# A change to a kernel

A Trainium2 kernel in raw Bass. Each change is traced through the code before it is run; then its result is given, and at the end why.

## The inputs

From the reference program:

~~~python
kernel_name = 'mk_conv_preact_d2_conv_nchw256_f6e5a5'
~~~

The reference program's inputs, by name, type and shape:

~~~text
x: float32 [1, 256, 96, 96]
L0_conv_Wq: float32 [256, 256]
L0_conv_bq: float32 [256]
L0_conv_Wk: float32 [256, 256]
L0_conv_bk: float32 [256]
L0_conv_Wv: float32 [256, 256]
L0_conv_bv: float32 [256]
L1_conv_Wc: float32 [256, 256]
L1_conv_bc: float32 [256]
L1_conv_Woff: float32 [4, 2, 256]
L1_conv_boff: float32 [4, 2]
L1_conv_Wwt: float32 [4, 256]
L1_conv_bwt: float32 [4]
~~~

## The kernel

This version passes the check below. Parts that the changes do not touch are left out, as marked.

~~~python
import itertools
from contextlib import ExitStack
import numpy as np
import concourse.bass as bass
from concourse import mybir
F32 = mybir.dt.float32
BF16 = mybir.dt.bfloat16
F32R = mybir.dt.float32r
U32 = mybir.dt.uint32
ALU = mybir.AluOpType
ACT = mybir.ActivationFunctionType
AX_X = mybir.AxisListType.X
ds = bass.ds
P = 128
C, H, W = 256, 96, 96
HW = H * W
CB = C // P
NT = HW // P
# ... lines 19 to 21 left out
HEADS = 4
NFLOW = 3 * HEADS
NPROJ = C + NFLOW
LEVELS = 255.0
ROUND = 1.5 * 2.0 ** 23
CHUNK = 512
NCH = HW // CHUNK
# ... lines 29 to 96 left out
def build(nc, x, WqT, bq, WvT, bv, WpT, bp, out):
# ... lines 98 to 100 left out
    out_c = out.rearrange("a (t p) h w -> p (a t) (h w)", p=P)
    table = nc.dram_tensor("table", (HW + W, 2 * C), F32, kind="Internal").ap()
    with ExitStack() as ctx:
        def sb(name, shape, dt=F32):
            return ctx.enter_context(nc.sbuf_tensor(name, shape, dt))
        def sem(name):
            return ctx.enter_context(nc.semaphore(name))
        ps = ctx.enter_context(nc.psum_tensor("ps", [P, 8, CHUNK], F32))
        xs = sb("xs", [P, CB, HW])
        ident = sb("ident", [P, P])
# ... lines 111 to 138 left out
        with ExitStack() as c0:
# ... lines 140 to 149 left out
            early = sb0("early", [P, 4 * C])
# ... lines 151 to 160 left out
            with ExitStack() as c1:
# ... lines 162 to 213 left out
                with nc.Block(no_gpsimd_drain=True) as block:
                    @block.sync
                    def _(sp):
                        for t in range(CB):
                            first = 0
                            for i, n in enumerate(PIECES[t]):
                                here = slice(first * CHUNK, (first + n) * CHUNK)
                                sp.dma_start(xs[:, t, here], x_c[t][:, here]).then_inc(x_landed[t][i], 16)
                                first += n
                            if t == 0:
                                sp.dma_start(group[:, :], k_["group"]).then_inc(c_landed, 16)
                                sp.dma_start(wv[:, :, :], WvT.rearrange("(t p) n -> p t n", p=P)).then_inc(w_landed, 16)
                                sp.dma_start(column("bvp"), bv).then_inc(w_landed, 16)
                        sp.dma_start(ana[:, :, :], k_["ana"].bitcast(BF16)).then_inc(ana_landed, 16)
                        sp.dma_start(identb[:, :], k_["identb"].bitcast(BF16)).then_inc(bq_landed, 16)
                        sp.dma_start(wq[:, :, :], WqT.rearrange("(t p) n -> p t n", p=P)).then_inc(bq_landed, 16)
                        sp.dma_start(wp[:, :, :], WpT.rearrange("(t p) n -> p t n", p=P)).then_inc(bq_landed, 16)
                        sp.dma_start(pick, k_["pick"].bitcast(BF16)).then_inc(bq_landed, 16)
                        for r in range(3):
                            sp.dma_start(bq3[r:r + 1, :], bq.rearrange("(a n) -> a n", a=1)).then_inc(bq_landed, 16)
                        sp.dma_start(column("eye3")[0:3, :], k_["ident"][0:3, 0:3]).then_inc(bq_landed, 16)
                        sp.dma_start(ident[:, :], k_["ident"]).then_inc(bq_landed, 16)
                        sp.dma_start(sel, k_["sel"]).then_inc(sel_landed, 16)
                        sp.wait_ge(bq_landed, 16 * 9)
                        sp.wait_ge(ana_landed, 16)
                    @block.vector
                    def _(dve):
# ... lines 241 to 246 left out
                        def chunk_stats(t):
                            j = 0
                            for i, n in enumerate(PIECES[t]):
                                dve.wait_ge(x_landed[t][i], 16)
                                for _ in range(n):
                                    V.bn_stats(stats[:, t, j, :], xs[:, t, j * CHUNK:(j + 1) * CHUNK]).then_inc(stats_done, 1)
# ... lines 253 to 373 left out
                    def _(act):
                        S = nc.scalar
# ... lines 376 to 414 left out
                        def two_steps(t, pair):
                            nxt = (t, pair + 1) if pair + 1 < half else (t + 1, 0)
                            for u in range(2):
                                act.wait_ge(abs_free, t * NQ + 2 * pair + u + CB * NQ + 1)
# ... lines 419 to 428 left out
                    def _(pe):
                        T = nc.tensor
# ... lines 431 to 479 left out
                        def v_quarter(n, chunk, i):
                            if i == 0:
                                pe.wait_ge(v_free, n + 2)
                            h, kb = i // 2, i % 2
# ... lines 484 to 514 left out
            with ExitStack() as c3:
                SLOTS = 3
                stage_all = sb0("stage", [P, SLOTS, 4 * C])
                stage = [[stage_all[:, i, h * 2 * C:(h + 1) * 2 * C].rearrange("p (a c) -> p a c", a=2) for h in range(2)]
                         for i in range(SLOTS)]
                stats = sb0("stats1", [P, CB, NCH, 6])
                ones_row = sb0("ones_row", [P, P])
                bias_row = sb0("bias_row", [P, NPROJ])
                grid = sb0("grid", [P, NT, NFLOW])
# ... lines 524 to 526 left out
                LAG = 4
# ... lines 528 to 546 left out
                parts_ready = sem("parts_ready")
# ... lines 548 to 566 left out
                stored = [sem(f"stored{i}") for i in range(SLOTS)]
# ... lines 568 to 570 left out
                LATE_V = EARLY_V + STEP_V
# ... lines 572 to 575 left out
                def sb3(name, shape, dt=F32):
                    return c3.enter_context(nc.sbuf_tensor(name, shape, dt))
                QUAD = 4 * C
                FLOWS = slice(C, C + 2 * HEADS)
                HEADS_COLS = slice(C, NPROJ)
                PAIRS = NT // 2
                BY_HEAD = ((3, 3, 2, 2), (3, 2, 2, 2), (3, 3, 3, 3), (3, 3, 3, 2))
                def kind(t):
                    return t % 2 + (2 if t >= NT - 2 else 0)
                ON_DVE = [[(k, q) for k in range(HEADS) for q in range(n[k])] for n in BY_HEAD]
                ON_PE = [[(k, q) for k in range(HEADS) for q in range(4) if (k, q) not in mine] for mine in ON_DVE]
                ND = [len(mine) for mine in ON_DVE]
                NP = [len(mine) for mine in ON_PE]
                HALF = 5
                TURNS = []
                for t in range(NT + 1):
                    rest = [(t - 1, n) for n in range(HALF, ND[kind(t - 1)])] if t > 0 else []
                    first = [(t, n) for n in range(HALF)] if t < NT else []
                    both = itertools.zip_longest(rest, first)
                    TURNS.append([a for two in both for a in two if a is not None])
                PLACE = {a: i for i, a in enumerate(itertools.chain(*TURNS))}
                SIZES = [1, 3, 8] + [12] * 5
                MOST = max(SIZES)
                FIRST = [sum(SIZES[:g]) for g in range(len(SIZES))]
                assert sum(SIZES) == NT
                GROUP_OF = [g for g, n in enumerate(SIZES) for _ in range(n)]
                UP_FRONT = 3
                FLOWS_AHEAD = 20
                weights = sb3("weights", [P, NT, HEADS, 4])
                wsum = sb3("wsum", [P, NT])
                index = sb3("index", [P, NT, HEADS], U32)
                wps = sb3("wps", [P, CB, NPROJ])
                mg_wide = sb3("mg_wide", [P, CB, P])
                first_x = late_first[:, :].rearrange("p (c n) -> p c n", c=CB)
                bias = sb3("bias", [P, C])
                pos = sb3("pos", [P, MOST, NFLOW])
                low = sb3("low", [P, MOST, 2 * HEADS])
                base = sb3("base", [P, MOST, 2 * HEADS])
                off = sb3("off", [P, MOST, 2 * HEADS])
                row = sb3("row", [P, MOST, HEADS])
                tent = sb3("tent", [P, 2, MOST, 2 * HEADS])
                top = sb3("top", [P, MOST])
                expo = sb3("expo", [P, MOST, HEADS])
                total = sb3("total", [P, MOST])
                share = sb3("share", [P, MOST])
# ... lines 621 to 650 stand in the diff
                sample = [pick_mask[:, 0:CB * 2 * P].rearrange("p (c n) -> p c n", c=CB), sb3("sample1", [P, CB, 2 * P])[:, :, :]]
                grid_landed = sem("grid_landed")
                mean1_in = sem("mean1_in")
                mean1_out = sem("mean1_out")
                var1_in = sem("var1_in")
# ... lines 656 to 664 left out
                flow_psum = sem("flow_psum")
                flow_taken = sem("flow_taken")
                off_ready = sem("off_ready")
                index_ready = sem("index_ready")
                dist_ready = sem("dist_ready")
                tent_ready = sem("tent_ready")
# ... lines 671 to 688 stand in the diff
                def flow_bank(g):
                    return (1, 4, 5)[g] if g < UP_FRONT else 7
                def added_by(t, n):
                    return PLACE[t, n] + 1
                def last_of_head(t, k):
# ... lines 694 to 699 stand in the diff
                        sp.wait_ge(parts_ready, 2)
                        sp.dma_start(bias_row[:, :], bp.rearrange("(a n) -> a n", a=1).broadcast_to([P, NPROJ])).then_inc(grid_landed, 16)
                        sp.dma_start(grid[:, :, :], k_["grid"]).then_inc(grid_landed, 16)
                        sp.wait_ge(zeros_ready, 1)
                        sp.dma_start(table[0:W, 0:C], zeros).then_inc(edges_stored, 16)
                        sp.dma_start(table[HW:HW + W, C:2 * C], zeros).then_inc(edges_stored, 16)
                        def store(n):
                            u = n % SLOTS
                            for h in range(2):
                                sp.wait_ge(stage_ready, 2 * n + h + 1)
                                r = chunk_of(n) * CHUNK + h * 2 * P
                                sp.dma_start(table[r + W:r + W + 2 * P, 0:C].rearrange("(a p) c -> p a c", p=P),
                                             stage[u][h]).then_inc(stored[u], 16)
                                sp.dma_start(table[r:r + 2 * P, C:2 * C].rearrange("(a p) c -> p a c", p=P),
                                             stage[u][h]).then_inc(stored[u], 16)
                        for n in range(NCH):
                            store(n)
# ... lines 717 to 729 stand in the diff
                        def biased_grid():
                            pool.wait_ge(grid_landed, 32)
                            nc.gpsimd.tensor_scalar(bias_row[:, FLOWS], bias_row[:, FLOWS], W / (W - 1.0), 0.0, ALU.mult, ALU.add) \
                                .then_inc(bias_row_ready, 1)
                            pool.wait_ge(bias_row_ready, 1)
                            nc.gpsimd.tensor_tensor(grid[:, :, :], grid[:, :, :],
                                                    bias_row[:, None, HEADS_COLS].broadcast_to([P, NT, NFLOW]), ALU.add) \
                                .then_inc(grid_ready, 1)
                        for n in range(NCH + LAG):
                            if n + 2 < NCH:
                                pool.wait_ge(parts_ready, 2 * n + 2)
                                synthesis(n + 2)
                            if n == 2:
                                biased_grid()
                            if n < LAG:
                                continue
                            pool.wait_ge(y_ready, n - LAG + 1)
                            here = columns(n - LAG)
# ... lines 748 to 770 stand in the diff
                    @block.vector
                    def _(dve):
                        V = nc.vector
                        V.tensor_copy(coef[:, :], ps[0:STACK, 6, 0:CB * P]).then_inc(coef_ready, 1)
                        dve.wait_ge(summed, 1)
                        both = ps[0:STACK, 4, :].rearrange("p (a n) -> p a n", a=2)
                        link(dve, V.tensor_copy(stack[:, :, :], both))
                        r = slice(2 * ROWS, STACK)
# ... lines 779 to 819 left out
                        def stat(n):
                            for cb in range(CB):
                                dve.wait_ge(x1_ready, 2 * n + cb + 1)
                                V.bn_stats(stats[:, cb, n, :], xs[:, cb, columns(n)]).then_inc(stats1_done, 1)
# ... lines 824 to 841 left out
                        for t in range(CB):
                            dve.wait_ge(x1_ready, 2 * (NCH - 1) + t + 1)
                            V.bn_stats(stats[:, t, NCH - 1, :], xs[:, t, columns(NCH - 1)]).then_inc(stats1_done, 1)
# ... lines 845 to 855 left out
                        for t in range(CB):
                            V.tensor_scalar(first_x[:, t, :], xs[:, t, 0:P], column("mg")[:, t:t + 1], None,
# ... lines 858 to 860 left out
                        V.tensor_tensor(wps[:, :, HEADS_COLS], wp[:, :, HEADS_COLS],
                                        column("rstd1")[:, :, None].broadcast_to([P, CB, NFLOW]), ALU.mult).then_inc(wps_ready, 1)
# ... lines 863 to 869 left out
                        def locate(g):
                            n, t0 = SIZES[g], FIRST[g]
                            r = slice(0, n)
                            dve.wait_ge(flow_psum, t0 + n)
                            both = ps[:, flow_bank(g), 0:n * NFLOW].rearrange("p (t f) -> p t f", f=NFLOW)
                            V.tensor_tensor(pos[:, r, :], both, grid[:, t0:t0 + n, :], ALU.add).then_inc(flow_taken, 1)
                            dve.wait_ge(flow_taken, g + 1)
                            at = pos[:, r, 0:2 * HEADS]
                            below = mark(V.tensor_scalar(low[:, r, :], at, -0.5, 0.0, ALU.add, ALU.max))
# ... lines 879 to 883 left out
                            V.tensor_scalar(index[:, t0:t0 + n, :], row[:, r, :], float(W), None, ALU.add).then_inc(index_ready, 1)
                            V.tensor_tensor(off[:, r, :], low[:, r, :], at, ALU.subtract).then_inc(off_ready, 1)
                        def soften(g):
                            n = SIZES[g]
                            r = slice(0, n)
                            logit = pos[:, r, 2 * HEADS:NFLOW]
                            link(dve, V.tensor_reduce(top[:, r], logit, AX_X, ALU.max))
                            V.tensor_tensor(expo[:, r, :], logit, top[:, r, None].broadcast_to([P, n, HEADS]), ALU.subtract) \
                                .then_inc(expo_in, 1)
                        def weigh(g):
                            n, t0 = SIZES[g], FIRST[g]
                            r = slice(0, n)
# ... lines 896 to 898 left out
                            link(dve, V.tensor_tensor(expo[:, r, :], expo[:, r, :], share[:, r, None].broadcast_to([P, n, HEADS]),
# ... lines 900 to 904 left out
                            for i in range(2):
                                for j in range(2):
                                    ins = V.tensor_tensor(weights[:, t0:t0 + n, :, 2 * i + j], pairs_of(tent[:, i, r, :], 0),
                                                          wy[:, j, r, :], ALU.mult)
                            link(dve, ins)
                            V.tensor_reduce(wsum[:, t0:t0 + n], weights[:, t0:t0 + n, :, :].rearrange("p t k q -> p t (k q)"),
                                            AX_X, ALU.add).then_inc(weights_ready, 1)
                        to_all = ps[:, 2, None, HEADS_COLS]
                        def shift(a, b):
                            return V.tensor_tensor(grid[:, a:b, :], to_all.broadcast_to([P, b - a, NFLOW]), grid[:, a:b, :], ALU.add)
                        up_front = FIRST[UP_FRONT]
# ... lines 916 to 922 left out
                        for t in range(CB):
                            V.tensor_scalar(wps[:, t, 0:C], wp[:, t, 0:C], column("rstd1")[:, t:t + 1], None,
# ... lines 925 to 928 left out
                        link(dve, shift(up_front, NT))
                        locate(2)
                        soften(2)
                        weigh(2)
                        def add(t, n):
                            p, i = t // 2, t % 2
# ... lines 935 to 948 stand in the diff
                                V.tensor_scalar(to, corner, weight, None, ALU.mult).then_inc(added, 1)
                            else:
                                dve.wait_ge(added, added_by(t, n - 1))
                                V.scalar_tensor_tensor(to, corner, weight, ps[:, DVE_SUM, i * C:(i + 1) * C],
# ... lines 953 to 959 stand in the diff
                        def result(p):
                            dve.wait_ge(projected, p + 1)
                            here = xs[:, :, p * 2 * P:(p + 1) * 2 * P]
                            V.tensor_tensor(here, ps[:, PROJECT[p % 2], :].rearrange("p (c n) -> p c n", c=CB), here,
                                            ALU.add).then_inc(out_ready, 1)
                        for p in range(PAIRS):
                            for g in range(UP_FRONT, len(SIZES)):
                                if max(FIRST[g] // 2 - 4, 0) == p:
# ... lines 968 to 973 left out
                            if p == LAST:
                                result(p - 3)
                            for g in range(UP_FRONT, len(SIZES)):
                                if FIRST[g] // 2 - 3 == p:
# ... lines 978 to 981 left out
                            if p == LAST:
                                result(p - 2)
                            elif p >= 3:
                                result(p - 3)
                        for a in TURNS[NT]:
                            add(*a)
                        join(NT - 1)
                        result(LAST - 1)
                        for i in range(2):
                            dve.wait_ge(projected, LAST + 1 + i)
                            here = xs[:, :, (NT - 2 + i) * P:(NT - 1 + i) * P]
                            V.tensor_tensor(here, ps[:, LAST_PROJECT[i], 0:2 * P].rearrange("p (c n) -> p c n", c=CB), here,
                                            ALU.add).then_inc(out_ready, 1)
                    @block.scalar
                    def _(act):
                        S = nc.scalar
                        def v_out(i):
                            chunk, bank = LATE_V[i]
                            act.wait_ge(late_v_psum, i + 1)
                            S.activation(v[:, 1, chunk * CHUNK:(chunk + 1) * CHUNK], ps[:, bank, :], ACT.Identity,
                                         bias=column("bvp")[:, 1:2]).then_inc(late_v_out, 1)
                        def square(n, cb):
                            act.wait_ge(parts_ready, 2 * n + cb + 1)
                            if n >= 1:
                                act.wait_ge(s2_ready, 2 * (n - 1) + cb + 1)
                            S.activation(sq_ring[cb][:, :], ps[:, 2 * cb, :], ACT.Square, scale=1.0 / HW)
                            S.activation(ps[:, 2 * cb + 1, :], ps[:, 2 * cb + 1, :], ACT.Square, scale=1.0 / HW) \
                                .then_inc(sq_ready, 1)
                        def root(n, cb):
                            act.wait_ge(s2_ready, 2 * n + cb + 1)
                            S.activation(s2_ring[n % 2][cb][:, :], s2_ring[n % 2][cb][:, :], ACT.Sqrt).then_inc(root_ready, 1)
                        def mask_out(r):
                            act.wait_ge(m_turned, r + 1)
                            S.copy(mask[0:SPLITS * BLOCKS, :], ps[0:SPLITS * BLOCKS, 5, 0:CHUNK // 2].bitcast(BF16)) \
                                .then_inc(mask_ready, 1)
                        def fill(n):
                            act.wait_ge(max_done, 2 * (n - 1) + 1)
                            S.copy(ps[:, 4, :], bias_q[:, :]).then_inc(bias_filled, 1)
                        def leave(n, h):
                            act.wait_ge(x1_turned, 2 * n + h + 1)
                            if h == 0 and n >= SLOTS:
                                act.wait_ge(stored[n % SLOTS], 64 * (n // SLOTS))
                            S.copy(stage[n % SLOTS][h].rearrange("p a c -> p (a c)"), ps[:, 6 + h, :]).then_inc(stage_ready, 1)
                        act.wait_ge(bias_psum, 1)
                        S.copy(bias_q[:, :], ps[:, 1, :]).then_inc(bias_kept, 1)
# ... lines 1027 to 1055 left out
                        S.activation(column("std"), ps[:, 3, 0:2], ACT.Sqrt, bias=column("eps")).then_inc(std1_out, 1)
                        def tents(g):
                            r = slice(0, SIZES[g])
# ... lines 1059 to 1061 left out
                            S.activation(tent[:, 0, r, :], off[:, r, :], ACT.Abs).then_inc(dist_ready, 1)
                            S.activation(tent[:, 1, r, :], off[:, r, :], ACT.Abs, bias=column("one")).then_inc(dist_ready, 1)
                            act.wait_ge(expo_in, g + 1)
                            S.activation(expo[:, r, :], expo[:, r, :], ACT.Exp).then_inc(expo_out, 1)
                            act.wait_ge(dist_ready, 2 * g + 2)
                            S.activation(tent[:, :, r, :], tent[:, :, r, :], ACT.Relu, scale=-1.0, bias=column("one")) \
                                .then_inc(tent_ready, 1)
                        def diags(t):
# ... lines 1070 to 1076 stand in the diff
                        def diag_sums(t):
                            if t >= DIAGS:
                                act.wait_ge(projected, (t - DIAGS) // 2 + 1)
                            S.activation(diag_sum[t % DIAGS], ident[:, :], ACT.Copy, scale=wsum[:, t:t + 1]).then_inc(sum_ready, 1)
                        def keep(p):
                            act.wait_ge(turned, p + 1)
# ... lines 1083 to 1093 stand in the diff
                            if p + 1 < PAIRS:
                                for t in range(2 * p + 2, 2 * p + 4):
                                    diags(t)
                            if p >= 1:
                                keep(p - 1)
                                for t in range(2 * p - 2, 2 * p):
                                    diag_sums(t)
                        for t in range(NT - 2, NT):
                            diag_sums(t)
                        for i in range(2):
                            act.wait_ge(turned, LAST + 1 + i)
                            if i == 0:
                                act.wait_ge(projected, LAST - 1)
                            S.copy(sample[LAST % 2][:, :, i * P:(i + 1) * P],
                                   ps[:, LAST_TURNED[i], 0:2 * P].rearrange("p (c n) -> p c n", c=CB)).then_inc(sample_ready, 1)
                    @block.tensor
                    def _(pe):
                        T = nc.tensor
                        def v_unit(i):
                            chunk, bank = LATE_V[i]
                            if i >= 2:
                                pe.wait_ge(late_v_out, i - 1)
                            for kb in range(CB):
                                m = T.matmul(ps[:, bank, :], wvs[:, kb, P:2 * P], xs[:, kb, chunk * CHUNK:(chunk + 1) * CHUNK],
                                             start=kb == 0, stop=kb == CB - 1)
                            m.then_inc(late_v_psum, 1)
                        def bias_rows(bank):
                            return T.matmul(ps[:, bank, :].rearrange("p (a c) -> p a c", a=2), ones[:, :],
                                            bqs[:, None, :].broadcast_to([P, 2, C]), start=True, stop=True)
                        def parts(n):
# ... lines 1124 to 1126 left out
                            for cb in range(CB):
                                if n >= 1:
                                    pe.wait_ge(s2_ready, 2 * (n - 1) + cb + 1)
                                for i in range(2):
                                    m = T.matmul(ps[:, 2 * cb + i, :], stack[:, i, cb * P:(cb + 1) * P], syn_ring[n % 2],
                                                 start=True, stop=True)
                                m.then_inc(parts_ready, 1)
                        def queries(n, h):
# ... lines 1135 to 1141 left out
                            for i in range(2 * h, 2 * h + 2):
                                o = ps[:, 4 + h, (i % 2) * C:(i % 2 + 1) * C]
                                for kb in range(CB):
                                    m = T.matmul(o, s2_ring[n % 2][kb][:, i * P:(i + 1) * P], wq[:, kb, :], start=False,
                                                 stop=kb == CB - 1, skip_group_check=True)
                            m.then_inc(q_ready, 1)
                        def mask_turn(r):
                            pe.wait_ge(m_ready, r + 1)
                            o = ps[0:SPLITS * BLOCKS, 5, 0:CHUNK // 2].bitcast(BF16)
                            for i in range(TPC):
                                m = T.transpose(o[:, i * P:(i + 1) * P], m_p[:, i, :, :].rearrange("p s b -> p (s b)"), identb[:, :])
                            m.then_inc(m_turned, 1)
                        def spread(n):
# ... lines 1155 to 1159 left out
                            elif n >= 2:
                                pe.wait_ge(stage_ready, 2 * (n - 2) + 2)
                            elif n == 1:
                                pe.wait_ge(y_ready, 1)
                            elif n == 0:
                                pe.wait_ge(late_v_out, len(LATE_V))
                            for cb in range(CB):
                                m = T.matmul(ps[:, spread_banks(n)[cb], :], pick[:, n % 3, cb * P:(cb + 1) * P], mask,
                                             start=True, stop=True)
                            m.then_inc(mask_psum, 1)
                        def turn(n):
# ... lines 1171 to 1173 left out
                            for h in range(2):
                                if n >= NCH - LAG - 1:
                                    pe.wait_ge(stage_ready, 2 * (n - 1) + h + 1)
                                for a in range(2):
                                    for cb in range(CB):
                                        at = chunk_of(n) * CHUNK + (2 * h + a) * P
                                        m = T.transpose(ps[:, 6 + h, a * C + cb * P:a * C + (cb + 1) * P],
                                                        xs[:, cb, at:at + P], ident[:, :])
# ... lines 1182 to 1185 left out
                        for i in range(2):
                            m = T.matmul(ps[0:STACK, 4, i * C:(i + 1) * C], sel[:, i, :], coef[:, :], start=True, stop=True)
# ... lines 1188 to 1193 left out
                        for n in range(NCH):
# ... lines 1195 to 1198 left out
                            elif n < len(STEP_V):
# ... lines 1200 to 1212 left out
                            spread(n)
                        for n in range(NCH - LAG, NCH):
                            turn(n)
                        pe.wait_ge(mean1_in, CB)
                        T.matmul(ps[:, 0, 0:2], group[:, :], column("mv").rearrange("p (t k) -> p k t", k=2)[:, 0, :],
# ... lines 1218 to 1223 stand in the diff
                            if i == 0 and g >= UP_FRONT:
                                if g == UP_FRONT:
# ... lines 1226 to 1235 stand in the diff
                                m = T.matmul(o, mg_wide[:, kb, :], wps[:, kb, cols], start=kb == 0, stop=kb == CB - 1 and not row)
                            if row:
                                m = T.matmul(o, ones_row[0:1, :], bias_row[0:1, cols], start=False, stop=True)
                            m.then_inc(bias_out, 1)
                        pe.wait_ge(first_ready, CB)
                        pe.wait_ge(wps_ready, 1)
                        for kb in range(CB):
                            m = T.matmul(ps[:, flow_bank(0), 0:NFLOW], first_x[:, kb, :], wps[:, kb, HEADS_COLS], start=kb == 0,
                                         stop=kb == CB - 1)
                        m.then_inc(flow_psum, 1)
                        pe.wait_ge(wide_ready, 1 + CB)
                        broadcast_bias(HEADS_COLS, 2, False)
                        pe.wait_ge(x1_ready, 2 * NCH)
                        for t in range(1, FLOWS_AHEAD):
                            flows(t)
                            if t == FIRST[1] + SIZES[1] - 1:
# ... lines 1252 to 1291 stand in the diff
                                pe.wait_ge(sample_ready, LAST - 1)
                            for cb in range(CB):
                                m = T.transpose(ps[:, LAST_TURNED[i], cb * P:(cb + 1) * P], sums[LAST % 2][:, i, cb * P:(cb + 1) * P],
                                                ident[:, :])
                            m.then_inc(turned, 1)
                        def last_project(i):
                            pe.wait_ge(sample_ready, LAST + 1 + i)
                            if i == 0:
                                pe.wait_ge(out_ready, LAST - 1)
                                pe.wait_ge(sum_ready, NT)
                            else:
                                pe.wait_ge(flow_taken, len(SIZES))
                            for cb in range(CB):
                                o = ps[:, LAST_PROJECT[i], cb * P:(cb + 1) * P]
                                for kb in range(CB):
                                    T.matmul(o, wps[:, kb, cb * P:(cb + 1) * P], sample[LAST % 2][:, kb, i * P:(i + 1) * P],
                                             start=kb == 0, stop=False)
                                m = T.matmul(o, bias[:, cb * P:(cb + 1) * P], diag_sum[(NT - 2 + i) % DIAGS], start=False, stop=True)
# ... lines 1310 to 1332 stand in the diff
def kernel(**inputs):
    import concourse.bacc as _bacc
    from concourse import mybir as _mybir
    from concourse.bass_utils import run_bass_kernel_spmd as _run
    g = {n: np.asarray(a) for n, a in inputs.items()}
    laid = {
        "x": g["x"],
        "WqT": g["L0_conv_Wq"].T, "bq": g["L0_conv_bq"],
        "WvT": g["L0_conv_Wv"].T, "bv": g["L0_conv_bv"].reshape(CB, P).T,
        "WpT": np.concatenate([g["L1_conv_Wc"], g["L1_conv_Woff"].reshape(2 * HEADS, C), g["L1_conv_Wwt"]]).T,
# ... lines 1343 to 1346 left out
    for name, a in laid.items():
        a = np.ascontiguousarray(a)
        arrays[f"in_{name}_dram"] = a
        args.append(nc.dram_tensor(f"in_{name}_dram", a.shape, _mybir.dt.from_np(a.dtype), kind="ExternalInput").ap())
    args.append(nc.dram_tensor("out_0_dram", (1, C, H, W), _mybir.dt.from_np(np.dtype("float32")),
                               kind="ExternalOutput").ap())
# ... lines 1353 to 1355 left out
~~~

## The check

Each version is built for the chip and then run in the instruction-level simulator with its race detector on. The run must end, and the outputs must be finite and agree with the reference within bounds. A version can fail by a data race, a semaphore race, a deadlock, NaN or inf, wrong values, a read of memory that it has not written, or a refusal by the build. The simulator fills memory that was never written with NaN and refuses most reads of bytes that still belong to an earlier tile. The race detector takes semaphore waits and drains, with what follows from them, as order. Queue order serves between TensorE's matmuls and transposes, except in the row-tile case below; on another engine it does not order a compute instruction's write after an earlier compute instruction's read, whatever the distance. It also counts as data races, when nothing orders them, two engines on one PSUM bank and 32-partition quadrant, reads included; two matmuls from different row tiles of one tiling mode into one bank and quadrant; and two Pool instructions in which different Q7 cores both read or both write the same 16 partitions, the cores being counted from each operand's start partition. A wait on an engine's compute instruction covers its earlier compute instructions. Most reads of SBUF or PSUM bytes last written under another tensor's name are refused, padding included.

## Change 1, to the kernel above

~~~diff
--- before.py
+++ after.py
@@ -621,30 +621,20 @@
                 wy = sb3("wy", [P, 2, MOST, HEADS])
                 DIAGS = 4
                 assert max(NP) < 8
-                MORE = 3
-                more = sb3("more", [P, MORE, QUAD])
                 v_flat = v[:, :, :].rearrange("p c n -> p (c n)")
                 places = [v_flat[:, i * QUAD:(i + 1) * QUAD] for i in range(CB * HW // QUAD)]
-                places += [stage_all[:, i, :] for i in range(SLOTS)] + [more[:, i, :] for i in range(MORE)] + [early[:, :]]
-                DONE_PAIRS = QUAD // (2 * P)
-                DONE_GROUPS = PAIRS // DONE_PAIRS
-                places += [xs[:, cb, i * QUAD:(i + 1) * QUAD] for i in range(DONE_GROUPS) for cb in range(CB)]
-                FIRST_DONE = len(places) - DONE_GROUPS * CB
-                JOINS = [2 * DONE_PAIRS * i + 22 for i in range(DONE_GROUPS)]
-                turn_of = list(range(DIAGS, FIRST_DONE))
-                uses = [0] * len(places)
-                held_by = [None] * len(places)
-                place_of, use_of, earlier = {}, {}, {}
-                for t in range(NT):
-                    if t in JOINS:
-                        i = FIRST_DONE + JOINS.index(t) * CB
-                        turn_of[0:0] = range(i, i + CB)
-                    for k in range(HEADS):
-                        a = turn_of.pop(0)
-                        turn_of.append(a)
-                        uses[a] += 1
-                        place_of[t, k], use_of[t, k], earlier[t, k] = a, uses[a], held_by[a]
-                        held_by[a] = (t, k)
+                places += [stage_all[:, i, :] for i in range(2)]
+                RING = 4
+                assert len(places) == DIAGS + RING * HEADS
+                def place_of(t, k):
+                    return DIAGS + t % RING * HEADS + k
+                def use_of(t):
+                    return t // RING + 1
+                ROLLED = (FIRST[5] - FLOWS_AHEAD) // 2
+                NO_FLOWS = (NT - FLOWS_AHEAD) // 2
+                assert (ROLLED - FIRST[4] // 2 + FLOWS_AHEAD // 2) % (MOST // 2) == 0 and ROLLED % 2 == 0 and NO_FLOWS % 2 == 0
+                ahead = [sb3(f"ahead{i}", [P, CB, 2 * P])[:, :, :] for i in range(2)]
+                ahead_ready = sem("ahead_ready")
                 diag = [[a[:, n * P:(n + 1) * P] for n in range(max(NP))] for a in places[:DIAGS]]
                 diag_sum = [a[:, 7 * P:8 * P] for a in places[:DIAGS]]
                 sums = [wq[:, :, :], wvs[:, :, :]]
@@ -671,18 +661,17 @@
                 expo_in = sem("expo_in")
                 expo_out = sem("expo_out")
                 weights_ready = sem("weights_ready")
-                landed = {i: sem(f"landed{i}") for i in range(len(places)) if uses[i]}
+                landed = {i: sem(f"landed{i}") for i in range(DIAGS, len(places))}
                 added = sem("added")
                 diag_ready = sem("diag_ready")
                 sum_ready = sem("sum_ready")
-                combined = sem("combined")
+                used = sem("used")
                 joined = sem("joined")
                 turned = sem("turned")
                 sample_ready = sem("sample_ready")
                 projected = sem("projected")
                 out_ready = sem("out_ready")
-                written = [sem(f"written{i}") for i in range(DONE_GROUPS)]
-                more_filled = sem("more_filled")
+                written = sem("written")
                 PE_SUM, DVE_SUM, TURNED, PROJECT = (0, 1), 2, (3, 4), (5, 6)
                 LAST = PAIRS - 1
                 LAST_TURNED, LAST_PROJECT = (TURNED[LAST % 2], PE_SUM[0]), (PROJECT[LAST % 2], 7)
@@ -694,6 +683,8 @@
                     return max(n for n, (head, _) in enumerate(ON_DVE[kind(t)]) if head == k)
                 def diags_by(t):
                     return sum(NP[kind(i)] for i in range(t + 1))
+                def used_by(t, k):
+                    return t * HEADS + k + 1
                 with nc.Block(no_gpsimd_drain=True) as block:
                     @block.sync
                     def _(sp):
@@ -717,13 +708,12 @@
                         for p in range(LAST):
                             sp.wait_ge(out_ready, p + 1)
                             sp.dma_start(out_c[:, :, p * 2 * P:(p + 1) * 2 * P], xs[:, :, p * 2 * P:(p + 1) * 2 * P]) \
-                                .then_inc(written[p // DONE_PAIRS], 16)
+                                .then_inc(written, 16)
                         for i in range(2):
                             sp.wait_ge(out_ready, LAST + 1 + i)
                             here = slice((NT - 2 + i) * P, (NT - 1 + i) * P)
-                            sp.dma_start(out_c[:, :, here], xs[:, :, here]).then_inc(written[LAST // DONE_PAIRS], 16)
-                        for i in range(DONE_GROUPS):
-                            sp.wait_ge(written[i], 16 * (DONE_PAIRS + (i == LAST // DONE_PAIRS)))
+                            sp.dma_start(out_c[:, :, here], xs[:, :, here]).then_inc(written, 16)
+                        sp.wait_ge(written, 16 * (PAIRS + 1))
                     @block.gpsimd
                     def _(pool):
                         nc.gpsimd.memset(zeros, 0.0).then_inc(zeros_ready, 1)
@@ -748,23 +738,17 @@
                             for cb in range(CB):
                                 nc.gpsimd.tensor_tensor(xs[:, cb, here], xs[:, cb, here], v[:, cb, here], ALU.add) \
                                     .then_inc(x1_ready, 1)
-                        nc.gpsimd.memset(more[:, :, :], 0.0).then_inc(more_filled, 1)
-                        pool.wait_ge(parts_ready, 2 * NCH)
-                        nc.gpsimd.memset(early[:, :], 0.0).then_inc(more_filled, 1)
                         for u in range(len(stored)):
                             pool.wait_ge(stored[u], 64 * (NCH // len(stored)))
                         pool.wait_ge(edges_stored, 32)
-                        pool.wait_ge(more_filled, 2)
                         for t in range(NT):
                             if t in FIRST:
                                 pool.wait_ge(index_ready, GROUP_OF[t] + 1)
                             for k in range(HEADS):
-                                a = place_of[t, k]
-                                if earlier[t, k]:
-                                    pool.wait_ge(added, added_by(earlier[t, k][0], last_of_head(*earlier[t, k])))
-                                    pool.wait_ge(combined, earlier[t, k][0] + 1)
-                                elif a >= FIRST_DONE:
-                                    pool.wait_ge(written[(a - FIRST_DONE) // CB], 16 * DONE_PAIRS)
+                                a = place_of(t, k)
+                                if t >= RING:
+                                    pool.wait_ge(added, added_by(t - RING, last_of_head(t - RING, k)))
+                                    pool.wait_ge(used, used_by(t - RING, k))
                                 nc.gpsimd.indirect_dma_start(places[a], None, table,
                                                              bass.IndirectOffsetOnAxis(ap=index[:, t, k:k + 1], axis=0)) \
                                     .then_inc(landed[a], 16)
@@ -935,14 +919,14 @@
                             mine = ON_DVE[kind(t)]
                             k, q = mine[n]
                             if n == 0 or mine[n - 1][0] != k:
-                                dve.wait_ge(landed[place_of[t, k]], 16 * use_of[t, k])
+                                dve.wait_ge(landed[place_of(t, k)], 16 * use_of(t))
                             if n == len(mine) - 1:
                                 if p >= 2:
                                     dve.wait_ge(turned, p - 1)
                                 to = sums[p % 2][:, i, :]
                             else:
                                 to = ps[:, DVE_SUM, i * C:(i + 1) * C]
-                            corner, weight = places[place_of[t, k]][:, q * C:(q + 1) * C], weights[:, t, k, q:q + 1]
+                            corner, weight = places[place_of(t, k)][:, q * C:(q + 1) * C], weights[:, t, k, q:q + 1]
                             if n == 0:
                                 if p >= 1:
                                     dve.wait_ge(added, added_by(t - 2, ND[kind(t - 2)] - 1))
@@ -953,7 +937,7 @@
                                                        ALU.mult, ALU.add).then_inc(added, 1)
                         def join(t):
                             p, i = t // 2, t % 2
-                            dve.wait_ge(combined, t + 1)
+                            dve.wait_ge(used, used_by(t, HEADS - 1))
                             dve.wait_ge(added, added_by(t, ND[kind(t)] - 1))
                             V.tensor_tensor(sums[p % 2][:, i, :], ps[:, PE_SUM[i], 0:C], sums[p % 2][:, i, :], ALU.add) \
                                 .then_inc(joined, 1)
@@ -1070,7 +1054,7 @@
                             if t in FIRST:
                                 act.wait_ge(weights_ready, GROUP_OF[t] + 1)
                             if t >= DIAGS:
-                                act.wait_ge(combined, t - DIAGS + 1)
+                                act.wait_ge(used, used_by(t - DIAGS, HEADS - 1))
                             for n, (k, q) in enumerate(ON_PE[kind(t)]):
                                 S.activation(diag[t % DIAGS][n], ident[:, :], ACT.Copy, scale=weights[:, t, k, q:q + 1]) \
                                     .then_inc(diag_ready, 1)
@@ -1083,11 +1067,18 @@
                             if p >= 2:
                                 act.wait_ge(projected, p - 1)
                             S.copy(sample[p % 2].rearrange("p c n -> p (c n)"), ps[:, TURNED[p % 2], :]).then_inc(sample_ready, 1)
+                        def fetch(p):
+                            if p - 2 >= ROLLED:
+                                act.wait_ge(flow_psum, 2 * (p - 1) + FLOWS_AHEAD)
+                            t = 2 * p + FLOWS_AHEAD
+                            S.copy(ahead[p % 2], xs[:, :, t * P:(t + 2) * P]).then_inc(ahead_ready, 1)
                         for g in range(UP_FRONT):
                             tents(g)
                             if g < 2:
                                 diags(g)
                         for p in range(PAIRS):
+                            if ROLLED <= p + 1 < NO_FLOWS:
+                                fetch(p + 1)
                             for g in range(UP_FRONT, len(SIZES)):
                                 if max(FIRST[g] // 2 - 4, 0) == p:
                                     tents(g)
@@ -1218,6 +1209,10 @@
                                  start=True, stop=True).then_inc(mean1_out, 1)
                         pe.wait_ge(var1_in, 1)
                         T.matmul(ps[:, 3, 0:2], group[:, :], column("e"), start=True, stop=True).then_inc(var1_out, 1)
+                        def flow_of(tile, bank, place):
+                            for kb in range(CB):
+                                m = T.matmul(ps[:, bank, place], tile[:, kb, :], wps[:, kb, C:NPROJ], start=kb == 0, stop=kb == CB - 1)
+                            m.then_inc(flow_psum, 1)
                         def flows(t):
                             g = GROUP_OF[t]
                             i = t - FIRST[g]
@@ -1226,10 +1221,7 @@
                                     pe.wait_ge(stage_ready, 2 * NCH)
                                 else:
                                     pe.wait_ge(flow_taken, g)
-                            for kb in range(CB):
-                                m = T.matmul(ps[:, flow_bank(g), i * NFLOW:(i + 1) * NFLOW], xs[:, kb, t * P:(t + 1) * P],
-                                             wps[:, kb, C:NPROJ], start=kb == 0, stop=kb == CB - 1)
-                            m.then_inc(flow_psum, 1)
+                            flow_of(xs[:, :, t * P:(t + 1) * P], flow_bank(g), slice(i * NFLOW, (i + 1) * NFLOW))
                         def broadcast_bias(cols, bank, row):
                             o = ps[:, bank, cols]
                             for kb in range(CB):
@@ -1252,40 +1244,46 @@
                                 pe.wait_ge(wps_ready, 1 + CB)
                                 pe.wait_ge(bias_row_ready, 1)
                                 broadcast_bias(slice(0, C), 3, True)
-                        def combine(t):
-                            i = t % 2
-                            pe.wait_ge(diag_ready, diags_by(t))
-                            if t >= 2:
-                                pe.wait_ge(joined, t - 1)
-                            mine = ON_PE[kind(t)]
+                        NP_PAIR = NP[0] + NP[1]
+                        def combine(at, u, i, of=(0, 1), first=False):
+                            mine = ON_PE[of[i]]
+                            pe.wait_ge(diag_ready, at(NP_PAIR, sum(NP[o] for o in of[:i + 1])))
+                            if not first:
+                                pe.wait_ge(joined, at(2, i - 1))
                             for n, (k, q) in enumerate(mine):
+                                a = place_of(2 * u + i, k)
                                 if n == 0 or mine[n - 1][0] != k:
-                                    pe.wait_ge(landed[place_of[t, k]], 16 * use_of[t, k])
-                                m = T.matmul(ps[:, PE_SUM[i], 0:C], diag[t % DIAGS][n], places[place_of[t, k]][:, q * C:(q + 1) * C],
+                                    pe.wait_ge(landed[a], at(8, 16 - 8 * u))
+                                m = T.matmul(ps[:, PE_SUM[i], 0:C], diag[2 * u + i][n], places[a][:, q * C:(q + 1) * C],
                                              start=n == 0, stop=n == len(mine) - 1)
-                            m.then_inc(combined, 1)
-                        def transpose(p):
-                            pe.wait_ge(joined, 2 * p + 2)
-                            if p >= 2:
-                                pe.wait_ge(sample_ready, p - 1)
+                                if n == len(mine) - 1 or mine[n + 1][0] != k:
+                                    m.then_inc(used, 1)
+                        def transpose(at, u, full=True):
+                            pe.wait_ge(joined, at(2, 2))
+                            if full:
+                                pe.wait_ge(sample_ready, at(1, -1))
                             for i in range(2):
                                 for cb in range(CB):
                                     a = cb * 2 * P + i * P
-                                    m = T.transpose(ps[:, TURNED[p % 2], a:a + P], sums[p % 2][:, i, cb * P:(cb + 1) * P], ident[:, :])
+                                    m = T.transpose(ps[:, TURNED[u], a:a + P], sums[u][:, i, cb * P:(cb + 1) * P], ident[:, :])
                             m.then_inc(turned, 1)
-                        def project(p):
-                            pe.wait_ge(sample_ready, p + 1)
-                            if p >= 2:
-                                pe.wait_ge(out_ready, p - 1)
-                            pe.wait_ge(sum_ready, 2 * p + 2)
+                        def project(at, u, full=True):
+                            pe.wait_ge(sample_ready, at(1, 1))
+                            if full:
+                                pe.wait_ge(out_ready, at(1, -1))
+                            pe.wait_ge(sum_ready, at(2, 2))
                             for cb in range(CB):
-                                o = ps[:, PROJECT[p % 2], cb * 2 * P:(cb + 1) * 2 * P]
+                                o = ps[:, PROJECT[u], cb * 2 * P:(cb + 1) * 2 * P]
                                 for kb in range(CB):
-                                    T.matmul(o, wps[:, kb, cb * P:(cb + 1) * P], sample[p % 2][:, kb, :], start=kb == 0, stop=False)
+                                    T.matmul(o, wps[:, kb, cb * P:(cb + 1) * P], sample[u][:, kb, :], start=kb == 0, stop=False)
                                 for i in range(2):
                                     m = T.matmul(o[:, i * P:(i + 1) * P], bias[:, cb * P:(cb + 1) * P],
-                                                 diag_sum[(2 * p + i) % DIAGS], start=False, stop=i == 1)
+                                                 diag_sum[2 * u + i], start=False, stop=i == 1)
                             m.then_inc(projected, 1)
+                        def pair(p):
+                            return lambda a, b: a * p + b
+                        def back(at, n):
+                            return lambda a, b: at(a, b - a * n)
                         def last_transpose(i):
                             pe.wait_ge(joined, NT - 1 + i)
                             if i == 0:
@@ -1310,23 +1308,45 @@
                             m.then_inc(projected, 1)
                         pe.wait_ge(bias_ready, 1)
                         pe.wait_ge(wps_ready, 1 + CB)
-                        for p in range(LAST):
-                            combine(2 * p)
-                            if p >= 3:
-                                project(p - 3)
-                            combine(2 * p + 1)
-                            if p == LAST - 1:
-                                project(p - 2)
-                            for t in range(2 * p + FLOWS_AHEAD, min(2 * p + FLOWS_AHEAD + 2, NT)):
-                                flows(t)
-                            if p >= 1:
-                                transpose(p - 1)
-                        combine(NT - 2)
-                        project(LAST - 2)
-                        transpose(LAST - 1)
-                        combine(NT - 1)
+                        def one_pair(at, u, make_flows, p=None):
+                            early_on = p is not None and p < 5
+                            combine(at, u, 0, first=p == 0)
+                            if p is None or p >= 3:
+                                project(back(at, 3), 1 - u, full=not early_on)
+                            combine(at, u, 1, first=p == 0)
+                            make_flows()
+                            if p is None or p >= 1:
+                                transpose(back(at, 1), 1 - u, full=not (p is not None and p < 3))
+                        for p in range(ROLLED):
+                            t = 2 * p + FLOWS_AHEAD
+                            one_pair(pair(p), p % 2, lambda: [flows(t + i) for i in range(2)], p)
+                        with pe.Fori(0, (NO_FLOWS - ROLLED) // (MOST // 2)) as turn_of_group:
+                            with pe.Fori(0, MOST // 4) as two:
+                                for u in range(2):
+                                    def at(a, b):
+                                        return turn_of_group * (a * MOST // 2) + two * (2 * a) + (a * (ROLLED + u) + b)
+                                    def later_flows():
+                                        if u == 0:
+                                            pe.wait_ge(flow_taken, turn_of_group + 5)
+                                        pe.wait_ge(ahead_ready, at(1, 1 - ROLLED))
+                                        for i in range(2):
+                                            flow_of(ahead[u][:, :, i * P:(i + 1) * P], flow_bank(5),
+                                                    ds(two * (4 * NFLOW) + (2 * u + i) * NFLOW, NFLOW))
+                                    one_pair(at, u, later_flows)
+                        with pe.Fori(0, (LAST - 1 - NO_FLOWS) // 2) as two:
+                            for u in range(2):
+                                def at(a, b):
+                                    return two * (2 * a) + (a * (NO_FLOWS + u) + b)
+                                one_pair(at, u, lambda: None)
+                        now = pair(LAST - 1)
+                        one_pair(now, 0, lambda: project(back(now, 2), 0))
+                        now = pair(LAST)
+                        combine(now, 1, 0, (2, 3))
+                        project(back(now, 2), 1)
+                        transpose(back(now, 1), 0)
+                        combine(now, 1, 1, (2, 3))
                         last_transpose(0)
-                        project(LAST - 1)
+                        project(back(now, 1), 0)
                         last_project(0)
                         last_transpose(1)
                         last_project(1)
~~~

### Trace

1. Hunks in order.
 - Places: `more`, `early` and the `xs` places go. `places` is 18 slices of `v` plus two stage slots. `place_of`/`use_of` become functions of `t % 4` and `t // 4`. New are `ahead` (two tiles) and `ahead_ready`.
 - Semaphores: `landed` covers indices 4 to 19, `combined` becomes `used`, `written` becomes single.
 - `used_by` is added.
 - SP: output DMAs count on one `written`.
 - Pool: fills and their waits go; gathers wait on `added` and `used` of tile t-4.
 - DVE: `add` and `join` use the new names.
 - ACT: `diags` waits on `used`; `fetch` copies `xs` into `ahead`.
 - PE: `flow_of`; `combine`/`transpose`/`project` take `at`; the pair loop becomes 8 unrolled pairs, two `Fori` nests and a tail.

2. Constants. HW=9216, NT=72, PAIRS=36, LAST=35, NCH=18. FIRST = 0,1,4,12,24,36,48,60. ROLLED=(36-20)/2=8, NO_FLOWS=26. The assert on `ROLLED` gives (8-12+10)%6=0. Places: 2*9216/1024=18, plus 2, equals 4+16. Both asserts hold. `more` frees 12 KiB per partition and `ahead` takes 4 KiB, so space shrinks.

3. Does `used_by(t,k)=4t+k+1` hold for every tile? It needs one increment per head per tile. PE heads hold 4 minus the DVE count: kind 0 gives 1,1,2,2; kind 1 gives 1,2,2,2; kind 2 gives 1,1,1,1; kind 3 gives 1,1,1,2. None is empty, and `ON_PE` is built in head order. `m.then_inc(used, 1)` fires at each head's last matmul. Tile 71 ends at 288. Only PE increments it, and the Trainium skill's TensorE page says matmuls start and complete in program order. The count is sound.

4. Can a gather overwrite a place still being read? Tile 4 head 0 takes place 4, as tile 0 head 0 did. Pool waits `added_by(0, last_of_head(0,0))` and `used` >= 1. The first covers the last DVE corner of that head, the second the last PE corner. Tile 71 waits on tile 67 likewise. Each head has at least two DVE corners, so `last_of_head` exists. Both consumers pass their `landed` wait before that release, so a second DMA cannot meet the earlier wait. First gathers: tiles 0 to 3 use `v` places 4 to 17 and stage slots 0 and 1. The retained waits `stored[u]` >= 64*6 cover every store from stage, and a store implies `stage_ready`. The `x1_ready` wait in `turn` is in left-out lines; the retained drain chain still ends at turned x1 for every chunk, and no removed line served it. The removed `parts_ready` wait stood before the memset of `early`, which is no longer a place.

5. `landed` in `combine`: `at(8, 16 - 8*u)`. p=0: 16. p=1: 8+8=16, tiles 2 and 3, first use. p=8: 80, tile 16, use 5, 16*5=80. p=35: 280+8=288, tile 70, use 18, 288. The DVE wait `16 * use_of(t)` agrees. Place and diagonal index `2*u+i` equal t%4 as long as u is p%2.

6. `diag_ready`: NP = 6,7,4,5, NP_PAIR=13. p=0: 6 and 13. p=8: 110 and 117. Last pair with `(2,3)`: 455+4 and 455+9. These match `diags_by`. `joined`: `at(2,i-1)` is t-1; p=0 skips both, as t>=2 did.

7. Do the loops visit each pair once? Nest one: 18/6=3 outer, 12//4=3 inner, u in 0,1, so 8+6*outer+2*two+u runs 8 to 25. Its `at(a,b)` is 6a*outer+2a*two+a(8+u)+b. Nest two: (34-26)/2=4 trips, pairs 26 to 33. Then 34 with u=0 and 35 with u=1. Parity agrees everywhere. `back(at,3)` turns b into b-3a: at p=8, `joined`-style (2,2) gives 12 for pair 5, right for `sum_ready`. `project` is full from p=5 (pair 2) and `transpose` from p=3 (pair 2), the old `p >= 2`. Pair 34 gives combine 68, project 31, combine 69, project 32, transpose 33; the tail gives combine 70, project 33, transpose 34, combine 71, project 34. The former order is preserved, and the lambdas are called inside the trip that makes them.

8. Flow columns and bank. At p=8 the tile is 36, group 5, column 0; at p=13, two=2, u=1 gives 96+24+12*i, tiles 46 and 47, offsets 10 and 11. `flow_bank(5)` is 7, as for groups 6 and 7. `flow_taken` waits are 5, 6, 7 by outer trip, equal to g for tiles 36, 48, 60. The repeated wait at each `two` is already met. The highest column is 143, inside the bank.

9. `ahead`: who writes and when? ACT at loop p runs `fetch(p+1)` for p+1 in 8..25, increments 1 to 18. PE waits `at(1,1-ROLLED)`: p=8 gives 1, p=25 gives 18. Source at p=25 is tiles 70 and 71, in bounds. Reuse: fetch(10) waits `flow_psum` >= 38; flows of pair 8 end at tile 37, count 38. Fetch(25) waits 68; pair 23 ends at tile 67. Both close exactly. ACT and PE may access SBUF, and the copy keeps F32.

10. Does moving the `xs` read to ACT race with `result`? `result(q)` writes tiles 2q, 2q+1. Those tiles are fetched for pair q-10, and `result(q)` waits `projected` q+1, issued by PE long after it waited `ahead_ready` for pair q-10. On the Pool side, ACT has already passed waits that follow from the gathers, which follow x1. Both ends are ordered.

11. Could the new ACT wait close a cycle? ACT iteration 15 starts with fetch(16), needing flows of pair 14. Those need `flow_taken` 6, that is `locate(5)`, at DVE p=14 (18-4), whose own `flow_psum` 48 comes from pair 13. Pair 14 also needs diagonals 28 and 29, made in ACT iteration 13, and `ahead_ready` 7, made there too. PE's project(11) needs keep(11), in ACT iteration 12. `tents(5)` is in ACT iteration 14. Nothing needed lies behind fetch(16). Iteration 9 with fetch(10), pair 8 and `locate(4)` at DVE p=8 repeats the pattern. Gathers run at most four tiles ahead while groups are located eight ahead, so the shorter ring closes no cycle.

12. Remaining: `join` and `diags` wait `used_by(...,3)`, all PE matmuls of the tile. `written` gets 35+2=37 increments of 16 and the only wait is 16*37, the full total, so the warning about in-flight DMAs sharing a semaphore does not bite.

13. The riskiest new access is the ACT write into `ahead[p % 2]` against the earlier PE read; `act.wait_ge(flow_psum, 2 * (p - 1) + FLOWS_AHEAD)` closes it. What remains open is whether the builder takes register expressions in waits and in the PSUM column `ds(...)`; no printed line speaks against it. The forecast is that the version passes.

Verdict before the run: it passes the check (chance of passing: 80 in 100).

### Result

The version passed the check.

## Why change 1 passed

A near version deadlocked:

~~~text
DeadlockException: Deadlock detected!
simulate(): machine quiescent with 5 timeline(s) still parked — deadlock:
  The program has branches, so an instruction said to be still to come may never run.
  Core 0: PE is stuck at I-8522 (EventSemaphore, just before kernel.py:1256): diag_ready (Sem213) is 464 and must be >= 466. Everything found on this core that adds to it has run; ACT I-7040 (Activation, kernel.py:1059) is the last in program order.
[cut]
~~~

From that version to this one:

~~~diff
--- before.py
+++ after.py
@@ -1246,6 +1246,7 @@
                                 broadcast_bias(slice(0, C), 3, True)
                         NP_PAIR = NP[0] + NP[1]
-                        def combine(at, u, i, mine, first=False):
-                            pe.wait_ge(diag_ready, at(NP_PAIR, len(mine) if i == 0 else NP_PAIR - NP[1] + len(mine)))
+                        def combine(at, u, i, of=(0, 1), first=False):
+                            mine = ON_PE[of[i]]
+                            pe.wait_ge(diag_ready, at(NP_PAIR, sum(NP[o] for o in of[:i + 1])))
                             if not first:
                                 pe.wait_ge(joined, at(2, i - 1))
@@ -1310,8 +1311,8 @@
                         def one_pair(at, u, make_flows, p=None):
                             early_on = p is not None and p < 5
-                            combine(at, u, 0, ON_PE[0], first=p == 0)
+                            combine(at, u, 0, first=p == 0)
                             if p is None or p >= 3:
                                 project(back(at, 3), 1 - u, full=not early_on)
-                            combine(at, u, 1, ON_PE[1], first=p == 0)
+                            combine(at, u, 1, first=p == 0)
                             make_flows()
                             if p is None or p >= 1:
@@ -1341,8 +1342,8 @@
                         one_pair(now, 0, lambda: project(back(now, 2), 0))
                         now = pair(LAST)
-                        combine(now, 1, 0, ON_PE[2])
+                        combine(now, 1, 0, (2, 3))
                         project(back(now, 2), 1)
                         transpose(back(now, 1), 0)
-                        combine(now, 1, 1, ON_PE[3])
+                        combine(now, 1, 1, (2, 3))
                         last_transpose(0)
                         project(back(now, 1), 0)
~~~

The easiest break was the diagonal count of the last pair. The printed `BY_HEAD` leaves 6, 7, 4 and 5 corners to the tensor engine, so `NP_PAIR` is 13 only for ordinary pairs. The last pair, `(2, 3)`, has 4 + 5 = 9.

In `combine`, `sum(NP[o] for o in of[:i + 1])` asks for 35·13 + 4 = 459 at tile 70 and 455 + 9 = 464 at tile 71. ACT's `diags` increments `diag_ready` once per entry of `ON_PE[kind(t)]`, 464 in all. The old `diags_by(t)` summed the real kinds and was safe in the same way.

The near version used `NP_PAIR - NP[1] + len(mine)` for i = 1. That is 13 - 7 + 5 = 11, which assumes that the pair's first tile has `NP[0]` = 6 diagonals where it has 4. The wait became 466. The message gives exactly this: `diag_ready` "is 464 and must be >= 466", with everything that adds to it already run. For ordinary pairs both formulas give 13, and tile 70's 459 was also right, so only tile 71's wait could hang.

The deciding rule comes from the code and the message: a wait may not ask for more than all its increments sum to.

The trace in hindsight. The forecast was right. Step 6 decided it: it recounted the last pair as "455+4 and 455+9", against the 464 increments that ACT makes, which is where the near version hung. The counts of steps 5, 7, 8, 9 and 12 come out the same when redone, among them 288 for tile 70, pairs 8 to 25, and 37 output DMAs. Step 4 rested on left-out lines of `turn` for the x1 order, and step 11 on the left-out DVE lines for where `locate` is called. Step 13 named the `ahead` reuse as riskiest, which its quoted wait closes. Its open doubt, register expressions in waits and in `ds(...)`, is settled for the build and the simulator; a chip run is not shown.

To carry over. When per-tile waits are folded into a per-pair linear formula for a rolled loop, recompute the threshold for the pair whose tiles have other counts, both tiles of it, and compare the last wait with the total of all increments.
